# A change to a kernel

A Trainium2 kernel in raw Bass. Each change is traced through the code before it is run; then its result is given, and at the end why.

## The inputs

The reference program's inputs, by name, type and shape:

~~~text
x: float32 [16, 128, 512]
ctx_512: float32 [16, 128, 128]
L0_xattn_q_norm_w: float32 [512]
L0_xattn_k_norm_w: float32 [128]
L0_xattn_w_out: float32 [512, 512]
L0_ffn_w_up_q: int32 [2048, 512]
L0_ffn_w_up_scale: float32 [2048, 8]
L0_ffn_b_up: float32 [2048]
L0_ffn_w_up_lora_a: float32 [512, 16]
L0_ffn_w_up_lora_b: float32 [16, 2048]
L0_ffn_w_down_q: int32 [512, 2048]
L0_ffn_w_down_scale: float32 [512, 32]
L0_ffn_b_down: float32 [512]
L0_ffn_w_down_lora_a: float32 [2048, 16]
L0_ffn_w_down_lora_b: float32 [16, 512]
~~~

## The kernel

This version passes the check below. Parts that the changes do not touch are left out, as marked.

~~~python
from contextlib import ExitStack
import concourse.bass as bass
import numpy as np
from concourse import mybir
F32 = mybir.dt.float32
F32R = mybir.dt.float32r
F16 = mybir.dt.float16
I32 = mybir.dt.int32
ALU = mybir.AluOpType
ACT = mybir.ActivationFunctionType
AXX = mybir.AxisListType.X
P = 128
EPS = 1e-5
SCALE_STEPS = 17
XN_SCALE = 1024.0
W_TOP, A_TOP, X2_TOP = 2.0 ** 13, 2.0 ** 10, 2.0 ** 14
BIG = 1e30
BPB = 4
SLOTS = 32
BASE = (0, 5, 11, 17)
R_STATS, R_CENTRE, R_ROPE = 0, 1, 2
R_KTURN, R_QTURN = 2, 3
R_SCORES = (4, 5, 6, 7)
R_EXP = (5, 6, 7, 8)
R_PROBS = (6, 7, 8, 9)
# ... lines 26 to 32 stand in the diff
    CK = ctx.shape[2]
    HD, NG = 32, 4
    NN = C // HD // NG
    H = wuq.shape[0]
    R = wua.shape[1]
    KC, HC = C // P, H // P
    NBLK = B // BPB
    QB = 64
    SC = float(np.float32(1.0) / np.sqrt(np.float32(HD)))
    assert T == P and CK == P and NBLK == 4 and HC == 16 and KC == 4 and NN == 4
    with ExitStack() as es:
        def sb(name, shape, dt=F32):
            return es.enter_context(nc.sbuf_tensor(name, shape, dt))
        def sem(name):
            return es.enter_context(nc.semaphore(name))
        wu_hi, wu_lo = sb("wu_hi", [P, KC, H], F16), sb("wu_lo", [P, KC, H], F16)
        wd_hi, wd_lo = sb("wd_hi", [P, HC, C], F16), sb("wd_lo", [P, HC, C], F16)
        wo_hi, wo_lo = sb("wo_hi", [P, NN, C], F32R), sb("wo_lo", [P, NN, C], F32R)
# ... lines 51 to 58 left out
        wo_raw = low_area[:, 0:2048].rearrange("p (j c) -> p j c", c=C)
        a_nat = low_area[:, 3072:3072 + (KC + HC) * R]
        a_parts = (low_area[:, 3392:3392 + (KC + HC) * R * 3 // 2].bitcast(F16)
# ... lines 62 to 64 left out
        qw_bc, kw_bc = high_area[:, 2368:2368 + C], high_area[:, 2880:2880 + CK]
        relu = sb("relu", [P, 2, BPB * P])
        R3 = 3 * R
        b_up_in, b_dn_in = high_area[0:R3, 0:H], sb("b_dn_in", [R3, C])
        b_up3 = low_area[0:R3, 2048:3072].bitcast(F16)
        a_dn3 = relu[0:R3].rearrange("p a b -> p (a b)").bitcast(F16)
        a_up3, b_dn3 = sb("a_up3", [R3, C], F16), sb("b_dn3", [R3, C], F16)
# ... lines 72 to 75 left out
        cw, sw = sb("cw", [P, C]), sb("sw", [P, C])
        cwk, swk = sb("cwk", [P, CK]), sb("swk", [P, CK])
        tabs = sb("tabs", [P, 2 * P + 2 * HD])
        ident, mask = tabs[:, 0:P], tabs[:, P:2 * P]
        cos_s, sin_s = tabs[:, 2 * P:2 * P + HD], tabs[:, 2 * P + HD:]
# ... lines 81 to 90 left out
        b_nat = sb("b_nat", [HC, P])
# ... lines 92 to 102 left out
        s_up, s_dn = sb("s_up", [P, HC, C // QB]), sb("s_dn", [P, KC, H // QB])
        b_up = sb("b_up", [P, HC])
        tops, tops_all = sb("tops", [P, 8]), sb("tops_all", [P, 8])
        tmp = sb("tmp", [P, 16])
        kap = sb("kap", [P, 8])
        su, sd = sb("su", [P, 1]), sb("sd", [P, 1])
        def bank(name):
            return es.enter_context(nc.psum_tensor(name, [P, 512], F32))
        ff = [bank("ff0"), bank("ff1")]
        sbk = [bank("sb0"), bank("sb1")]
        tb = [bank("tb0"), bank("tb1")]
        pvb = bank("pvb")
        prb = bank("prb")
        norm_w_in = sem("norm_w_in")
        consts_in, scales_in, wout_in = sem("consts_in"), sem("scales_in"), sem("wout_in")
# ... lines 118 to 122 left out
        y_free = [sem(f"y_free{i}") for i in range(BPB)]
        tops_zero, tops_ready, tops_reduced = sem("tops_zero"), sem("tops_ready"), sem("tops_reduced")
        scale_steps, scales_ready = sem("scale_steps"), sem("scales_ready")
        tables_ready, pool_consts, diag_zero = sem("tables_ready"), sem("pool_consts"), sem("diag_zero")
        bias_scaled = sem("bias_scaled")
        a_high, a_low, b_high, b_low = sem("a_high"), sem("a_low"), sem("b_high"), sem("b_low")
        ident_cast, b_turned = sem("ident_cast"), sem("b_turned")
        a_turned, a_copied = sem("a_turned"), sem("a_copied")
        wo_ordered = sem("wo_ordered")
        wo_turned, wo_high, wo_low = sem("wo_turned"), sem("wo_high"), sem("wo_low")
# ... lines 133 to 152 left out
        wo_nat = y
        def after(eng, s, value):
            if not isinstance(value, int) or value > 0:
                eng.wait_ge(s, value)
        def halves(v, swap):
            v = v.rearrange("p (h s d) -> p h s d", s=2, d=HD // 2)
            return v[:, :, ::-1, :] if swap else v
        def scale_of(t):
            g, j = divmod(t, 4)
            v = s_up[:, t, :] if g < 4 else s_dn[:, j, 8 * (g - 4):8 * (g - 4) + 8]
            return v.unsqueeze(2).broadcast_to([P, 8, QB])
# ... lines 164 to 169 stand in the diff
        def _(sp):
            def load_batch(A, c):
                after(sp, x1_ready, 4 * A - 3 + c)
                sp.dma_start(xt[:, c, :], x[4 * A + c]).then_inc(x_in[c], 16)
                after(sp, heads_out, 4 * A - 3 + c)
                sp.dma_start(kvt[:, c, :], ctx[4 * A + c]).then_inc(kv_in[c], 16)
            def load_group(g):
                if g >= 4:
# ... lines 178 to 196 stand in the diff
            load_batch(0, 3)
            for g in range(4, 8):
                load_group(g)
            with sp.Fori(0, NBLK - 1) as i:
                for c in range(BPB):
                    load_batch(i + 1, c)
        @block.gpsimd
        def _(pool):
            pool.dma_start(b_up_flat, wub.rearrange("r (a c) -> (r a) c", a=P // R)).then_inc(b_flat_in, 16)
# ... lines 206 to 220 stand in the diff
                pool.wait_ge(wq_in[g % 4], 16 * (g // 4 + 1))
                pool.tensor_scalar(v, vi, -7.5, 1.0, ALU.add, ALU.mult).then_inc(deq_g1, 1)
                pool.wait_ge(deq_g1, t // 2 + 1)
# ... lines 224 to 230 stand in the diff
                    p = c % 2
                    if r in R_PROBS:
                        m = r - R_PROBS[0]
                        pool.wait_ge(inv_sums, 4 * (n - 1) + m + 1)
# ... lines 235 to 240 stand in the diff
                    p = c % 2
                    if r == R_STATS:
                        pool.wait_ge(kv_in[c], 16 * A + 16)
                        kv = kvt[:, c, :]
                        after(pool, k_turned, n - 1)
                        pool.tensor_tensor(k_cos[:], kv, cwk[:], ALU.mult).then_inc(k_parts, 1)
                        pool.tensor_tensor(halves(k_sin[:], False), halves(kv, True), halves(swk[:], False),
                                           ALU.mult).then_inc(k_parts, 1)
                        pool.wait_ge(k_parts, 2 * n)
                        pool.tensor_tensor(k_sum[:], k_cos[:], k_sin[:], ALU.add).then_inc(k_summed, 1)
                        pool.wait_ge(norm_args, 2 * n)
                        pool.tensor_tensor(inv[:, p, :], arg[:, p, :], minus_half[:], ALU.pow).then_inc(norms, 1)
                        pool.wait_ge(norms, n)
                        pool.wait_ge(k_summed, n)
                        pool.tensor_tensor(k[:], k_sum[:], inv[:, p, 1:2].broadcast_to([P, CK]), ALU.mult).then_inc(k_ready, 1)
                    if r == R_CENTRE:
                        pool.wait_ge(x_centred, n)
                        pool.tensor_tensor(t_cos[:], xc[:], cw[:], ALU.mult).then_inc(q_cos, 1)
                    if r == R_PROJ:
                        pool.wait_ge(arg2_ready, n)
                        pool.tensor_tensor(inv2[:, p:p + 1], arg2[:, p:p + 1], minus_half[:, 0:1],
                                           ALU.pow).then_inc(norm2, 1)
            def residual(F, c):
# ... lines 264 to 284 stand in the diff
        @block.scalar
        def _(act):
            act.dma_start(tabs[:], tabs_d).then_inc(consts_in, 16)
            act.dma_start(a_nat[:, 0:KC * R].rearrange("p (c r) -> p c r", r=R),
                          wua.rearrange("(c p) r -> p c r", p=P)).then_inc(scales_in, 16)
            act.dma_start(a_nat[:, KC * R:].rearrange("p (c r) -> p c r", r=R),
                          wda.rearrange("(c p) r -> p c r", p=P)).then_inc(scales_in, 16)
            act.dma_start(b_nat[:], bu.rearrange("(c p) -> c p", p=P)).then_inc(scales_in, 16)
            def order_wout():
                act.wait_ge(wout_in, 16)
                for j in range(KC):
                    act.activation(wo_nat[:, j, :].rearrange("p (n g d) -> p n g d", g=NG, d=HD),
                                   wo_raw[:, j, :].rearrange("p (g n d) -> p n g d", g=NG, d=HD),
# ... lines 298 to 313 stand in the diff
                    act.wait_ge(a_turned, i + 1)
                    act.activation(dst, ff[i % 2][0:R3, :].bitcast(F16)[:, 0:n], ACT.Copy).then_inc(a_copied, 1)
            def weights(s):
                act.wait_ge(w_turned, s + 1)
                dst = wu_hi[:, s % 4, 512 * (s // 4):512 * (s // 4) + 512] if s < 16 else wd_hi[:, s - 16, :]
                act.activation(dst, ff[s % 2][:], ACT.Copy).then_inc(w_high, 1)
            def attention(A, s):
                for c in range(BPB):
                    r = s - BASE[c]
                    n = 4 * A + c + 1
                    p = c % 2
                    if r == R_STATS:
                        act.wait_ge(kv_in[c], 16 * A + 16)
                        act.activation(sq_junk[:], kvt[:, c, :], ACT.Square, accum_out=ssq[:, p:p + 1]).then_inc(ctx_sq, 1)
                    if r == R_KTURN:
                        act.wait_ge(k_turned, n)
                        if isinstance(A, int) and c == 0:
                            act.wait_ge(diag_zero, 2)
                        for g in range(NG):
                            d = slice(HD * g, HD * g + HD)
                            last = act.activation(kD_hi[d, g, :], pvb[d, 0:P], ACT.Copy)
                        last.then_inc(k_high, 1)
                    if r == R_QTURN:
                        act.wait_ge(q_turned, n)
                        act.activation(qT_hi[:].rearrange("p n t -> p (n t)"), prb[:], ACT.Copy).then_inc(q_high, 1)
                    if r in R_PT:
                        m = r - R_PT[0]
                        act.wait_ge(probs_turned, 4 * (n - 1) + m + 1)
                        act.activation(prT[:, :, m, :], tb[m % 2][:].rearrange("p (g t) -> p g t", g=NG),
                                       ACT.Copy).then_inc(probsT, 1)
                    if r == R_PV:
                        act.wait_ge(heads_out, n)
                        act.activation(oT_hi[:].rearrange("p n t -> p (n t)"), pvb[:], ACT.Copy).then_inc(o_high, 1)
                    if s == TURN2[c]:
                        act.wait_ge(xn2_turned, n)
                        act.activation(xnT_hi[:, :, P * c:P * c + P], prb[:].rearrange("p (k t) -> p k t", k=KC),
                                       ACT.Copy, scale=XN_SCALE).then_inc(xn_high, 1)
                for c in range(BPB):
                    r = s - BASE[c]
                    n = 4 * A + c + 1
                    p = c % 2
                    if r in R_EXP:
                        m = r - R_EXP[0]
                        act.wait_ge(row_max, 4 * (n - 1) + m + 1)
                        for g in range(NG):
                            j = 4 * m + g
                            last = act.activation(pr[:, m, g, :], pr[:, m, g, :], ACT.Exp,
                                                  bias=nmax[:, p, j:j + 1], scale=-1.0,
                                                  accum_out=rsum[:, p, j:j + 1])
                        last.then_inc(exps, 1)
            def hidden(F, h):
# ... lines 365 to 367 left out
                act.activation(relu[:, h % 2, :], ff[h % 2][:], ACT.Relu, bias=b_up[:, h:h + 1],
                               scale=su[:]).then_inc(relu_done, 1)
                act.wait_ge(relu_done, 16 * F + h + 1)
                act.activation(x2_hi[:, h, :], relu[:, h % 2, :], ACT.Copy).then_inc(x2_high, 1)
            def store(F, t):
                act.wait_ge(down_read, 4 * F + 4 + t + 1)
                act.dma_start(out_v[4 * F + t], y[:, t, :]).then_inc(y_free[t], 16)
            def feed_forward(F, s):
                if 1 <= s <= 16:
                    hidden(F, s - 1)
                if s in (20, 24, 28):
                    store(F, (s - 20) // 4)
            for s in range(SLOTS + LAG + 1):
                if s > LAG:
                    weights(s - LAG - 1)
                if s < SLOTS:
                    attention(0, s)
# ... lines 385 to 397 stand in the diff
                    feed_forward(i, s)
                    attention(i + 1, s)
                store(i, 3)
            for s in range(SLOTS):
                feed_forward(NBLK - 1, s)
            store(NBLK - 1, 3)
            for t in range(BPB):
                act.wait_ge(y_free[t], 16 * NBLK + 16)
        @block.tensor
        def _(pe):
            def turn(dst, src, **kw):
                return pe.matmul(dst, src, ident[0:src.shape[0], 0:src.shape[0]], is_transpose=True, **kw)
            def wout_turn(m):
                if m == 0:
                    pe.wait_ge(consts_in, 16)
                    pe.wait_ge(wo_ordered, KC)
# ... lines 414 to 429 stand in the diff
                                            a_parts[:, b].rearrange("p k r -> p (k r)"), ident16[:])
                    last.then_inc(a_turned, 1)
            def weights(s):
                if s < 2:
                    pe.wait_ge(a_copied, 3)
                elif s < 30:
                    pe.wait_ge(w_low, s - 1)
# ... lines 437 to 452 stand in the diff
                for t in range(4):
                    last = turn(ff[s % 2][:, P * t:P * t + P], stage[:, g % 4, t, P * j:P * j + P],
                                start=False, stop=(t == 3), skip_group_check=True)
                last.then_inc(w_turned, 1)
            def attention(A, s):
                for c in range(BPB):
                    r = s - BASE[c]
                    n = 4 * A + c + 1
                    if r == R_KTURN:
                        pe.wait_ge(k_ready, n)
                        if isinstance(A, int) and c == 0:
                            pe.wait_ge(consts_in, 16)
                        after(pe, o_low, 4 * A + before(PV_AT, s))
                        turn(pvb[:, 0:P], k[:], start=True, stop=True).then_inc(k_turned, 1)
                    if r == R_QTURN:
                        pe.wait_ge(q_ready, n)
                        after(pe, x1_ready, 4 * A + before(PROJ_AT, s))
                        after(pe, xn_low, 4 * A + before(TURN2, s))
                        for m in range(NN):
                            last = turn(prb[:, P * m:P * m + P], q[:, P * m:P * m + P], start=True, stop=True)
                        last.then_inc(q_turned, 1)
                    if r in R_SCORES:
                        m = r - R_SCORES[0]
# ... lines 476 to 481 stand in the diff
                            last = pe.matmul(sbk[m % 2][:], a[:, m, :], b[:].rearrange("p g t -> p (g t)"),
                                             start=(i == 0), stop=(i == 2))
                        last.then_inc(scores, 1)
# ... lines 485 to 492 stand in the diff
                        last.then_inc(probs_turned, 1)
                    if r == R_PV:
                        pe.wait_ge(probsT, 4 * n)
                        after(pe, o_low, n - 1)
                        for g in range(NG):
                            d = slice(HD * g, HD * g + HD)
                            last = pe.matmul(pvb[d, :], kvt[:, c, d], prT[:, g].rearrange("p n t -> p (n t)"),
                                             start=True, stop=True)
                        last.then_inc(heads_out, 1)
                    if r == R_PROJ:
                        pe.wait_ge(o_low, n)
                        after(pe, x1_ready, n - 1)
                        after(pe, xn_low, 4 * A + before(TURN2, s))
                        if isinstance(A, int) and c == 0:
                            pe.wait_ge(wo_low, NN)
                        terms = ((oT_hi, wo_hi), (oT_lo, wo_hi), (oT_hi, wo_lo))
                        for i, (a, b) in enumerate(terms):
                            for m in range(NN):
                                last = pe.matmul(prb[:], a[:, m, :], b[:, m, :],
                                                 start=(i == 0 and m == 0), stop=(i == 2 and m == NN - 1))
                        last.then_inc(projected, 1)
                    if s == TURN2[c]:
# ... lines 515 to 517 left out
                        for m in range(KC):
                            last = turn(prb[:, P * m:P * m + P], xn2[:, c % 2, P * m:P * m + P], start=True, stop=True)
                        last.then_inc(xn2_turned, 1)
            def feed_forward(F, s):
                if s < HC:
# ... lines 523 to 529 left out
                    for m in range(KC):
                        for i, (a, b) in enumerate(terms):
                            last = pe.matmul(ff[s % 2][:], a[:, m, P * s:P * s + P], b[:, m, :],
                                             start=(m == 0 and i == 0), stop=(m == KC - 1 and i == 2))
                    last.then_inc(up_done, 1)
                else:
                    t, part = divmod(s - HC, 4)
# ... lines 537 to 542 left out
                    for h in range(4 * part, 4 * part + 4):
                        if t == 0:
                            pe.wait_ge(x2_low, 16 * F + h + 1)
                        for i, (a, b) in enumerate(terms):
                            last = pe.matmul(ff[t % 2][:], a[:, h, P * t:P * t + P], b[:, h, :],
                                             start=(h == 0 and i == 0), stop=(h == HC - 1 and i == 2))
                    if part == 3:
                        last.then_inc(down_done, 1)
# ... lines 551 to 562 stand in the diff
            pe.wait_ge(w_low, 28)
            pe.wait_ge(down_read, 4)
            with pe.Fori(0, NBLK - 1) as i:
                for s in range(SLOTS):
                    attention(i + 1, s)
                    feed_forward(i, s)
            for s in range(SLOTS):
                feed_forward(NBLK - 1, s)
# ... lines 571 to 580 stand in the diff
                dve.wait_ge(scales_in, 16 * 5)
                dve.wait_ge(b_flat_in, 16 * 2)
                for j, v in enumerate((s_up[:].rearrange("p a b -> p (a b)"), s_dn[:].rearrange("p a b -> p (a b)"),
                                       a_nat[:, 0:KC * R], a_nat[:, KC * R:], b_up_flat, b_dn_flat, b_nat[:])):
                    dve.tensor_reduce(tops[0:v.shape[0], j:j + 1], v, AXX, ALU.max,
                                      apply_absolute_value=True).then_inc(tops_ready, 1)
# ... lines 587 to 629 stand in the diff
                dve.wait_ge(wq_in[g % 4], 16 * (g // 4 + 1))
                dve.scalar_tensor_tensor(stage[:, g % 4, j, :].rearrange("p (b c) -> p b c", c=QB),
                                         stage_i[:, g % 4, j, :].rearrange("p (b c) -> p b c", c=QB), -7.5,
                                         scale_of(t), ALU.add, ALU.mult).then_inc(deq_v, 1)
            def weights(s):
                dve.wait_ge(w_high, s + 1)
                cols = slice(512 * (s // 4), 512 * (s // 4) + 512)
# ... lines 637 to 643 stand in the diff
                    p = c % 2
                    if r in R_PROBS:
# ... lines 646 to 651 stand in the diff
                    p = c % 2
                    if r == R_STATS:
                        dve.wait_ge(x_in[c], 16 * A + 16)
                        dve.bn_stats(stats[:, p, :], xt[:, c, :]).then_inc(x_stats, 1)
                    if r == R_CENTRE:
                        dve.wait_ge(norms, n)
                        after(dve, q_cos, n - 1)
# ... lines 659 to 664 stand in the diff
                        dve.wait_ge(q_cos, n)
                        dve.wait_ge(q_sin, n)
                        after(dve, q_turned, n - 1)
                        dve.tensor_tensor(q[:].rearrange("p (n g d) -> p g n d", g=NG, d=HD),
# ... lines 669 to 674 stand in the diff
                        dve.scalar_tensor_tensor(pr[:, m], sbk[m % 2][:].rearrange("p (g t) -> p g t", g=NG), -SC,
                                                 mask.unsqueeze(1).broadcast_to([P, NG, P]),
                                                 ALU.mult, ALU.add).then_inc(masked, 1)
                        dve.wait_ge(masked, 4 * (n - 1) + m + 1)
                        dve.tensor_reduce(nmax[:, p, 4 * m:4 * m + 4], pr[:, m], AXX, ALU.min).then_inc(row_max, 1)
            def attention_late(A, s):
                for c in range(BPB):
                    r = s - BASE[c]
                    n = 4 * A + c + 1
                    p = c % 2
                    if r == R_STATS:
                        dve.wait_ge(ctx_sq, n)
                        dve.wait_ge(x_stats, n)
                        dve.tensor_scalar(arg[:, p, 1:2], ssq[:, p:p + 1], 1.0 / CK, EPS,
                                          ALU.mult, ALU.add).then_inc(norm_args, 1)
                        dve.bn_aggr(mv[:, p, :], stats[:, p, :]).then_inc(x_moments, 1)
                        dve.wait_ge(x_moments, n)
                        dve.tensor_scalar(arg[:, p, 0:1], mv[:, p, 1:2], 1.0 + EPS, EPS * EPS,
                                          ALU.mult, ALU.add).then_inc(norm_args, 1)
                    if r == R_KTURN:
# ... lines 695 to 697 left out
                        for g in range(NG):
                            d = slice(HD * g, HD * g + HD)
                            last = dve.tensor_tensor(kD_lo[d, g, :], pvb[d, 0:P], kD_hi[d, g, :].bitcast(F32),
# ... lines 701 to 712 left out
                    if r == R_PROJ:
# ... lines 714 to 722 left out
                        dve.tensor_scalar(arg2[:, p:p + 1], mv2[:, p, 1:2], EPS, None, ALU.add).then_inc(arg2_ready, 1)
                    if r == R_NORM2:
                        dve.wait_ge(norm2, n)
                        after(dve, xn2_turned, n - 2)
                        dve.tensor_scalar(xn2[:, p, :], x1[:, c, :], mv2[:, p, 0:1], inv2[:, p:p + 1],
                                          ALU.subtract, ALU.mult).then_inc(xn2_ready, 1)
                    if s == TURN2[c]:
                        dve.wait_ge(xn_high, n)
                        dve.scalar_tensor_tensor(xnT_lo[:, :, P * c:P * c + P], prb[:].rearrange("p (k t) -> p k t", k=KC),
                                                 XN_SCALE, xnT_hi[:, :, P * c:P * c + P],
                                                 ALU.mult, ALU.subtract).then_inc(xn_low, 1)
            def result(F, t):
                dve.wait_ge(down_done, 4 * F + t + 1)
                dve.wait_ge(y_base, 4 * F + t + 1)
                dve.scalar_tensor_tensor(y[:, t, :], ff[t % 2][:], sd[:], y[:, t, :],
                                         ALU.mult, ALU.add).then_inc(down_read, 1)
            def x2_lows(F, s):
                if 1 <= s <= 16:
# ... lines 741 to 767 stand in the diff
                result(i, 3)
            for s in range(SLOTS):
# ... lines 770 to 776 left out
def shape_tables(T=128, HD=32, theta=10000.0):
    f = np.float32
    inv_freq = f(1.0) / np.power(f(theta), np.arange(0, HD, 2, dtype=f) / f(HD)).astype(f)
# ... lines 780 to 799 left out
~~~

## The check

Each version is built for the chip and then run in the instruction-level simulator with its race detector on. The run must end, and the outputs must be finite and agree with the reference within bounds. A version can fail by a data race, a semaphore race, a deadlock, NaN or inf, wrong values, a read of memory that it has not written, or a refusal by the build. The simulator fills memory that was never written with NaN and refuses most reads of bytes that still belong to an earlier tile. The race detector takes semaphore waits and drains, with what follows from them, as order. Queue order serves between TensorE's matmuls and transposes, except in the row-tile case below; on another engine it does not order a compute instruction's write after an earlier compute instruction's read, whatever the distance. It also counts as data races, when nothing orders them, two engines on one PSUM bank and 32-partition quadrant, reads included; two matmuls from different row tiles of one tiling mode into one bank and quadrant; and two Pool instructions in which different Q7 cores both read or both write the same 16 partitions, the cores being counted from each operand's start partition. A wait on an engine's compute instruction covers its earlier compute instructions. Most reads of SBUF or PSUM bytes last written under another tensor's name are refused, padding included.

## Change 1, to the kernel above

~~~diff
--- before.py
+++ after.py
@@ -26,7 +26,9 @@
 R_PT = (7, 8, 9, 10)
 R_PV, R_PROJ, R_NORM2 = 11, 12, 13
 TURN2 = (16, 19, 25, 31)
-LAG = 6
+DEQ_LEAD = 5
+WOUT_AT = 3
+LAG = 3
 def build(nc, x, ctx, qw, kw, wo, wuq, wus, bu, wua, wub, wdq, wds, bd, wda, wdb,
           tabs_d, out):
     B, T, C = x.shape
@@ -164,6 +166,11 @@
         block = es.enter_context(nc.Block())
         def before(slots, s, itself=False):
             return sum(v < s or (itself and v == s) for v in slots)
+        b_pieces = ((b_up3[:, 0:512], b_up_in[:, 0:512], 4), (b_up3[:, 512:], b_up_in[:, 512:], 4),
+                    (b_dn3[:], b_dn_in[:], 5))
+        def tiles_to_dequantise(s):
+            t = s - LAG + DEQ_LEAD
+            return range(DEQ_LEAD - LAG + 2) if s == 1 else range(t, t + 1) if 1 < s and t < SLOTS else ()
         PV_AT = tuple(v + R_PV for v in BASE)
         PROJ_AT = tuple(v + R_PROJ for v in BASE)
         @block.sync
@@ -178,19 +185,19 @@
                     after(sp, w_turned, 4 * (g - 3))
                 src = wuq_v[g] if g < 4 else wdq_v[g - 4]
                 sp.dma_start(stage_i[:, g % 4], src).then_inc(wq_in[g % 4], 16)
+            sp.dma_start(s_up[:], wus.rearrange("(c p) b -> p c b", p=P)).then_inc(scales_in, 16)
+            sp.dma_start(s_dn[:], wds.rearrange("(c p) b -> p c b", p=P)).then_inc(scales_in, 16)
             load_batch(0, 0)
-            for src, dst in ((qw, qw_bc), (kw, kw_bc)):
+            for src, dst in ((kw, kw_bc), (qw, qw_bc)):
                 n = src.shape[0]
                 sp.dma_start(dst, src.rearrange("(a n) -> a n", a=1).broadcast_to([P, n])).then_inc(norm_w_in, 16)
-            sp.dma_start(s_up[:], wus.rearrange("(c p) b -> p c b", p=P)).then_inc(scales_in, 16)
-            sp.dma_start(s_dn[:], wds.rearrange("(c p) b -> p c b", p=P)).then_inc(scales_in, 16)
-            sp.dma_start(wo_raw, wo.rearrange("(j p) c -> p j c", p=P)).then_inc(wout_in, 16)
+            load_group(0)
             load_batch(0, 1)
-            load_group(0)
             for i in range(3):
                 sp.dma_start(b_up_in[R * i:R * i + R], wub).then_inc(b_in, 16)
                 sp.dma_start(b_dn_in[R * i:R * i + R], wdb).then_inc(b_in, 16)
             load_group(1)
+            sp.dma_start(wo_raw, wo.rearrange("(j p) c -> p j c", p=P)).then_inc(wout_in, 16)
             load_batch(0, 2)
             load_group(2)
             load_group(3)
@@ -206,15 +213,12 @@
             pool.dma_start(b_dn_flat, wdb.rearrange("r (a c) -> (r a) c", a=P // R)).then_inc(b_flat_in, 16)
             pool.dma_start(bd_bc[:], bd.rearrange("(a n) -> a n", a=1).broadcast_to([P, C])).then_inc(down_bias_in, 16)
             pool.memset(minus_half[:], -0.5).then_inc(pool_consts, 1)
-            pool.wait_ge(norm_w_in, 16 * 2)
-            pool.wait_ge(consts_in, 16)
-            for dst, w, tab, swap in ((cwk, kw_bc, cos_s, False), (swk, kw_bc, sin_s, True),
-                                      (cw, qw_bc, cos_s, False), (sw, qw_bc, sin_s, True)):
-                n = w.shape[1] // HD
-                pool.tensor_tensor(halves(dst[:], False), halves(w, swap),
-                                   tab.rearrange("p (s d) -> p s d", s=2).unsqueeze(1).broadcast_to([P, n, 2, HD // 2]),
-                                   ALU.mult).then_inc(tables_ready, 1)
-            pool.wait_ge(tables_ready, 4)
+            def rotary_tables(*tables):
+                for dst, w, tab, swap in tables:
+                    n = w.shape[1] // HD
+                    pool.tensor_tensor(halves(dst[:], False), halves(w, swap),
+                                       tab.rearrange("p (s d) -> p s d", s=2).unsqueeze(1).broadcast_to([P, n, 2, HD // 2]),
+                                       ALU.mult).then_inc(tables_ready, 1)
             def dequant(t):
                 g, j = divmod(t, 4)
                 v, vi = stage[:, g % 4, j, :], stage_i[:, g % 4, j, :]
@@ -224,7 +228,7 @@
                 pool.wait_ge(scales_ready, 2)
                 pool.tensor_tensor(v.rearrange("p (b c) -> p b c", c=QB), v.rearrange("p (b c) -> p b c", c=QB),
                                    scale_of(t), ALU.mult).then_inc(deq_g, 1)
-            def attention(A, s):
+            def probabilities(A, s):
                 for c in range(BPB):
                     r = s - BASE[c]
                     n = 4 * A + c + 1
@@ -235,6 +239,7 @@
                         pool.tensor_tensor(pr[:, m], pr[:, m],
                                            rinv[:, p, 4 * m:4 * m + 4].unsqueeze(2).broadcast_to([P, NG, P]),
                                            ALU.mult).then_inc(probs, 1)
+            def attention(A, s):
                 for c in range(BPB):
                     r = s - BASE[c]
                     n = 4 * A + c + 1
@@ -264,21 +269,29 @@
                 pool.wait_ge(x1_ready, 4 * F + c + 1)
                 pool.wait_ge(y_free[c], 16 * F + 16)
                 pool.tensor_tensor(y[:, c, :], x1[:, c, :], bd_bc[:], ALU.add).then_inc(y_base, 1)
+            pool.wait_ge(norm_w_in, 16 * 2)
+            pool.wait_ge(consts_in, 16)
+            rotary_tables((cwk, kw_bc, cos_s, False), (swk, kw_bc, sin_s, True))
+            pool.wait_ge(tables_ready, 2)
             attention(0, 0)
+            pool.wait_ge(tops_ready, 7)
+            pool.partition_all_reduce(tops_all[:], tops[:], P, bass.bass_isa.ReduceOp.max).then_inc(tops_reduced, 1)
+            rotary_tables((cw, qw_bc, cos_s, False), (sw, qw_bc, sin_s, True))
             for t in (kD_hi, kD_lo):
                 pool.memset(t[:].bitcast(F32), 0.0).then_inc(diag_zero, 1)
-            pool.wait_ge(tops_ready, 7)
-            pool.partition_all_reduce(tops_all[:], tops[:], P, bass.bass_isa.ReduceOp.max).then_inc(tops_reduced, 1)
+            pool.wait_ge(tables_ready, 4)
             for s in range(1, SLOTS + LAG):
+                probabilities(0, s)
+                for t in tiles_to_dequantise(s):
+                    if t % 2:
+                        dequant(t)
                 attention(0, s)
-                t = s - LAG + 4
-                if 0 <= t < SLOTS and t % 2:
-                    dequant(t)
             pool.wait_ge(down_bias_in, 16)
             with pool.Fori(0, NBLK - 1) as i:
                 for s in range(SLOTS):
                     if s < BPB:
                         residual(i, s)
+                    probabilities(i + 1, s)
                     attention(i + 1, s)
             for c in range(BPB):
                 residual(NBLK - 1, c)
@@ -298,16 +311,17 @@
                                    ACT.Copy).then_inc(wo_ordered, 1)
             def wout_high(m):
                 act.wait_ge(wo_turned, m + 1)
-                act.activation(wo_hi[:, m, :], ff[m % 2][:], ACT.Copy).then_inc(wo_high, 1)
+                act.activation(wo_hi[:, m, :], tb[m % 2][:], ACT.Copy).then_inc(wo_high, 1)
             def lora_high():
                 act.wait_ge(scale_steps, SCALE_STEPS)
-                for i in (0, 2):
-                    for cols, chunks, kx in ((slice(0, KC * R), slice(0, KC), 2), (slice(KC * R, None), slice(KC, None), 3)):
-                        act.activation(a_parts[:, chunks, i, :], a_nat[:, cols].rearrange("p (c r) -> p c r", r=R),
-                                       ACT.Identity, scale=kap[:, kx:kx + 1]).then_inc(a_high, 1)
+                for cols, chunks, kx in ((slice(0, KC * R), slice(0, KC), 2), (slice(KC * R, None), slice(KC, None), 3)):
+                    src = a_nat[:, cols].rearrange("p (c r) -> p c r", r=R)
+                    act.activation(a_parts[:, chunks, 0:3:2, :],
+                                   src.unsqueeze(2).broadcast_to([P, src.shape[1], 2, R]),
+                                   ACT.Identity, scale=kap[:, kx:kx + 1]).then_inc(a_high, 1)
                 act.wait_ge(b_in, 16 * 6)
-                act.activation(b_up3, b_up_in, ACT.Identity, scale=kap[0:R3, 4:5]).then_inc(b_high, 1)
-                act.activation(b_dn3[:], b_dn_in[:], ACT.Identity, scale=kap[0:R3, 5:6]).then_inc(b_high, 1)
+                for dst, src, kx in b_pieces:
+                    act.activation(dst, src, ACT.Identity, scale=kap[0:R3, kx:kx + 1]).then_inc(b_high, 1)
             def lora_copy():
                 for i, dst in enumerate((a_up3[:], a_dn3[:, 0:1024], a_dn3[:, 1024:2048])):
                     n = 1024 if i else 512
@@ -385,13 +399,13 @@
                 if s == 0:
                     act.wait_ge(consts_in, 16)
                     act.activation(ident16[:], ident, ACT.Copy).then_inc(ident_cast, 1)
+                if s == 1:
+                    lora_high()
+                if s == 2:
+                    lora_copy()
                     order_wout()
-                if 1 <= s <= NN:
-                    wout_high(s - 1)
-                if s == LAG - 3:
-                    lora_high()
-                if s == LAG - 1:
-                    lora_copy()
+                if WOUT_AT < s <= WOUT_AT + NN:
+                    wout_high(s - WOUT_AT - 1)
             act.wait_ge(bias_scaled, 1)
             with act.Fori(0, NBLK - 1) as i:
                 for s in range(SLOTS):
@@ -414,16 +428,14 @@
                 if m >= 2:
                     pe.wait_ge(wo_low, m - 1)
                 for j in range(KC):
-                    last = turn(ff[m % 2][:, P * j:P * j + P], wo_nat[:, j, P * m:P * m + P], start=True, stop=True)
+                    last = turn(tb[m % 2][:, P * j:P * j + P], wo_nat[:, j, P * m:P * m + P], start=True, stop=True)
                 last.then_inc(wo_turned, 1)
             def lora_turn():
                 pe.wait_ge(ident_cast, 1)
-                pe.wait_ge(a_high, 4)
+                pe.wait_ge(a_high, 2)
                 pe.wait_ge(a_low, 2)
                 for i, chunks in enumerate((range(0, 4), range(4, 12), range(12, 20))):
-                    if i < 2:
-                        pe.wait_ge(wo_low, i + 3)
-                    else:
+                    if i == 2:
                         pe.wait_ge(a_copied, 1)
                     for j, b in enumerate(chunks):
                         last = pe.transpose(ff[i % 2][0:R3, 64 * j:64 * j + 64].bitcast(F16),
@@ -437,16 +449,16 @@
                 else:
                     pe.wait_ge(down_read, s - 29)
                 g, j = divmod(s, 4)
-                if s == 0:
-                    pe.wait_ge(b_high, 2)
-                    pe.wait_ge(b_low, 2)
+                if s in (0, 4):
+                    pe.wait_ge(b_high, 1 if s == 0 else 3)
+                    pe.wait_ge(b_low, 1 if s == 0 else 3)
                 if s < 16:
                     a, b = a_up3[:, P * j:P * j + P], b_up3[:, 512 * g:512 * g + 512]
                 else:
                     a, b = a_dn3[:, P * (s - 16):P * (s - 16) + P], b_dn3[:]
                 lora = pe.matmul(ff[s % 2][:], a, b, start=True, stop=False, skip_group_check=True)
-                if s < BPB:
-                    lora.then_inc(y_free[s], 16)
+                if 8 <= s < 8 + BPB:
+                    lora.then_inc(y_free[s - 8], 16)
                 if j == 0:
                     pe.wait_ge(deq_v, 2 * g + 2)
                     pe.wait_ge(deq_g, 2 * g + 2)
@@ -476,6 +488,8 @@
                         if m == 0:
                             pe.wait_ge(q_low, n)
                             pe.wait_ge(k_low, n)
+                            if isinstance(A, int) and c == 0:
+                                pe.wait_ge(bias_scaled, 1)
                         after(pe, masked, 4 * (n - 1) + m - 1)
                         terms = ((qT_hi, kD_hi), (qT_lo, kD_hi), (qT_hi, kD_lo))
                         for i, (a, b) in enumerate(terms):
@@ -485,8 +499,8 @@
                     if r in R_PT:
                         m = r - R_PT[0]
                         pe.wait_ge(probs, 4 * (n - 1) + m + 1)
-                        if isinstance(A, int) and c == 0 and m == 0:
-                            pe.wait_ge(bias_scaled, 1)
+                        if isinstance(A, int) and c == 0 and m < 2:
+                            pe.wait_ge(wo_low, NN - 1 + m)
                         after(pe, probsT, 4 * (n - 1) + m - 1)
                         for g in range(NG):
                             last = turn(tb[m % 2][:, P * g:P * g + P], pr[:, m, g, :], start=True, stop=True)
@@ -551,12 +565,12 @@
             for s in range(SLOTS + LAG):
                 if s < SLOTS:
                     attention(0, s)
-                if s < NN:
-                    wout_turn(s)
-                if s == 2:
+                if WOUT_AT <= s < WOUT_AT + NN:
+                    wout_turn(s - WOUT_AT)
+                if s == 1:
                     pe.wait_ge(scales_in, 16 * 5)
-                    turn(tb[0][:, 0:HC], b_nat[:], start=True, stop=True).then_inc(b_turned, 1)
-                if s == LAG - 2:
+                    turn(sbk[0][:, 0:HC], b_nat[:], start=True, stop=True).then_inc(b_turned, 1)
+                if s == 1:
                     lora_turn()
                 if s >= LAG:
                     weights(s - LAG)
@@ -571,10 +585,11 @@
         @block.vector
         def _(dve):
             step = [0]
-            def link(ins):
+            def link(ins, wait=True):
                 step[0] += 1
                 ins.then_inc(scale_steps, 1)
-                dve.wait_ge(scale_steps, step[0])
+                if wait:
+                    dve.wait_ge(scale_steps, step[0])
             def find_tops():
                 dve.memset(tops[:], 0.0).then_inc(tops_zero, 1)
                 dve.wait_ge(tops_zero, 1)
@@ -587,43 +602,42 @@
             def find_scales():
                 dve.wait_ge(tops_reduced, 1)
                 lora, deq, wtop, wpow, ytop, atop, apow = (tmp[:, 2 * i:2 * i + 2] for i in range(7))
-                link(dve.tensor_tensor(lora, tops_all[:, 2:4], tops_all[:, 4:6], ALU.mult))
-                link(dve.tensor_scalar(deq, tops_all[:, 0:2], 7.5, 1e-30, ALU.mult, ALU.add))
+                link(dve.tensor_tensor(lora, tops_all[:, 2:4], tops_all[:, 4:6], ALU.mult), wait=False)
+                link(dve.tensor_scalar(deq, tops_all[:, 0:2], 7.5, 1e-30, ALU.mult, ALU.add), wait=False)
                 link(dve.tensor_scalar(atop, tops_all[:, 2:4], 1e-30, None, ALU.add))
                 link(dve.scalar_tensor_tensor(wtop, lora, float(R), deq, ALU.mult, ALU.add))
                 link(dve.scalar_tensor_tensor(ytop[:, 0:1], wtop[:, 0:1], float(C), tops_all[:, 6:7], ALU.mult, ALU.add))
-                for dst, src in ((wpow, wtop), (apow, atop), (ytop[:, 1:2], ytop[:, 0:1])):
-                    link(dve.tensor_scalar(dst.bitcast(I32), src.bitcast(I32), 0x7F800000, None, ALU.bitwise_and))
-                link(dve.reciprocal(kap[:, 0:2], wpow))
-                link(dve.reciprocal(kap[:, 2:4], apow))
+                for dst, src, wait in ((wpow, wtop, False), (apow, atop, False), (ytop[:, 1:2], ytop[:, 0:1], True)):
+                    link(dve.tensor_scalar(dst.bitcast(I32), src.bitcast(I32), 0x7F800000, None, ALU.bitwise_and), wait)
+                link(dve.reciprocal(kap[:, 0:2], wpow), wait=False)
+                link(dve.reciprocal(kap[:, 2:4], apow), wait=False)
                 link(dve.reciprocal(kap[:, 6:7], ytop[:, 1:2]))
-                link(dve.tensor_scalar(kap[:, 0:2], kap[:, 0:2], W_TOP, None, ALU.mult))
-                link(dve.tensor_scalar(kap[:, 2:4], kap[:, 2:4], A_TOP, None, ALU.mult))
+                link(dve.tensor_scalar(kap[:, 0:2], kap[:, 0:2], W_TOP, None, ALU.mult), wait=False)
+                link(dve.tensor_scalar(kap[:, 2:4], kap[:, 2:4], A_TOP, None, ALU.mult), wait=False)
                 link(dve.tensor_scalar(kap[:, 6:7], kap[:, 6:7], X2_TOP, None, ALU.mult))
-                link(dve.scalar_tensor_tensor(kap[:, 4:6], kap[:, 0:2], 1.0 / A_TOP, apow, ALU.mult, ALU.mult))
-                link(dve.tensor_scalar(su[:], wpow[:, 0:1], kap[:, 6:7], 1.0 / (W_TOP * XN_SCALE), ALU.mult, ALU.mult))
-                link(dve.tensor_scalar(sd[:], wpow[:, 1:2], ytop[:, 1:2], 1.0 / (W_TOP * X2_TOP), ALU.mult, ALU.mult))
+                link(dve.scalar_tensor_tensor(kap[:, 4:6], kap[:, 0:2], 1.0 / A_TOP, apow, ALU.mult, ALU.mult), wait=False)
+                link(dve.tensor_scalar(su[:], wpow[:, 0:1], kap[:, 6:7], 1.0 / (W_TOP * XN_SCALE), ALU.mult, ALU.mult), wait=False)
+                link(dve.tensor_scalar(sd[:], wpow[:, 1:2], ytop[:, 1:2], 1.0 / (W_TOP * X2_TOP), ALU.mult, ALU.mult), wait=False)
                 for v, kx in ((s_up[:], kap[:, 0:1]), (s_dn[:], kap[:, 1:2])):
                     dve.tensor_scalar(v, v, kx, None, ALU.mult).then_inc(scales_ready, 1)
                 assert step[0] == SCALE_STEPS
                 dve.wait_ge(b_turned, 1)
-                dve.tensor_scalar(b_up[:], tb[0][:, 0:HC], kap[:, 6:7], None, ALU.mult).then_inc(bias_scaled, 1)
+                dve.tensor_scalar(b_up[:], sbk[0][:, 0:HC], kap[:, 6:7], None, ALU.mult).then_inc(bias_scaled, 1)
                 dve.wait_ge(scales_ready, 2)
             def lora_low():
-                dve.wait_ge(a_high, 4)
+                dve.wait_ge(a_high, 2)
                 for cols, chunks, kx in ((slice(0, KC * R), slice(0, KC), 2), (slice(KC * R, None), slice(KC, None), 3)):
                     dve.scalar_tensor_tensor(a_parts[:, chunks, 1, :], a_nat[:, cols].rearrange("p (c r) -> p c r", r=R),
                                              kap[:, kx:kx + 1], a_parts[:, chunks, 0, :],
                                              ALU.mult, ALU.subtract).then_inc(a_low, 1)
-                dve.wait_ge(b_high, 2)
                 rows = slice(2 * R, R3)
-                dve.scalar_tensor_tensor(b_up3[rows], b_up_in[rows], kap[rows, 4:5], b_up3[rows],
-                                         ALU.mult, ALU.subtract).then_inc(b_low, 1)
-                dve.scalar_tensor_tensor(b_dn3[rows], b_dn_in[rows], kap[rows, 5:6], b_dn3[rows],
-                                         ALU.mult, ALU.subtract).then_inc(b_low, 1)
+                for i, (dst, src, kx) in enumerate(b_pieces):
+                    dve.wait_ge(b_high, i + 1)
+                    dve.scalar_tensor_tensor(dst[rows], src[rows], kap[rows, kx:kx + 1], dst[rows],
+                                             ALU.mult, ALU.subtract).then_inc(b_low, 1)
             def wout_low(m):
                 dve.wait_ge(wo_high, m + 1)
-                dve.tensor_tensor(wo_lo[:, m, :], ff[m % 2][:], wo_hi[:, m, :].bitcast(F32),
+                dve.tensor_tensor(wo_lo[:, m, :], tb[m % 2][:], wo_hi[:, m, :].bitcast(F32),
                                   ALU.subtract).then_inc(wo_low, 1)
             def dequant(t):
                 g, j = divmod(t, 4)
@@ -637,7 +651,7 @@
                 hi, lo = ((wu_hi[:, s % 4, cols], wu_lo[:, s % 4, cols]) if s < 16 else
                           (wd_hi[:, s - 16, :], wd_lo[:, s - 16, :]))
                 dve.tensor_tensor(lo, ff[s % 2][:], hi, ALU.subtract).then_inc(w_low if s < 28 else down_read, 1)
-            def attention_early(A, s):
+            def inverse_sums(A, s):
                 for c in range(BPB):
                     r = s - BASE[c]
                     n = 4 * A + c + 1
@@ -646,6 +660,7 @@
                         m = r - R_PROBS[0]
                         dve.wait_ge(exps, 4 * (n - 1) + m + 1)
                         dve.reciprocal(rinv[:, p, 4 * m:4 * m + 4], rsum[:, p, 4 * m:4 * m + 4]).then_inc(inv_sums, 1)
+            def attention_early(A, s):
                 for c in range(BPB):
                     r = s - BASE[c]
                     n = 4 * A + c + 1
@@ -659,6 +674,8 @@
                         dve.tensor_scalar(xc[:], xt[:, c, :], mv[:, p, 0:1], inv[:, p, 0:1],
                                           ALU.subtract, ALU.mult).then_inc(x_centred, 1)
                         dve.wait_ge(x_centred, n)
+                        if isinstance(A, int) and c == 0:
+                            dve.wait_ge(tables_ready, 4)
                         dve.tensor_tensor(halves(t_sin[:], False), halves(xc[:], True), halves(sw[:], False),
                                           ALU.mult).then_inc(q_sin, 1)
                     if r == R_ROPE:
@@ -669,6 +686,10 @@
                                           t_cos[:].rearrange("p (g n d) -> p g n d", g=NG, d=HD),
                                           t_sin[:].rearrange("p (g n d) -> p g n d", g=NG, d=HD),
                                           ALU.add).then_inc(q_ready, 1)
+                for c in range(BPB):
+                    r = s - BASE[c]
+                    n = 4 * A + c + 1
+                    p = c % 2
                     if r in R_SCORES:
                         m = r - R_SCORES[0]
                         dve.wait_ge(scores, 4 * (n - 1) + m + 1)
@@ -741,27 +762,30 @@
                     h = s - 1
                     dve.wait_ge(x2_high, 16 * F + h + 1)
                     dve.tensor_tensor(x2_lo[:, h, :], relu[:, h % 2, :], x2_hi[:, h, :], ALU.subtract).then_inc(x2_low, 1)
-            for s in range(SLOTS + LAG + 1):
+            for s in range(SLOTS + LAG + 2):
+                if s < SLOTS:
+                    inverse_sums(0, s)
+                if s == 1:
+                    find_scales()
+                if s > LAG + 1:
+                    weights(s - LAG - 2)
+                for t in tiles_to_dequantise(s):
+                    if t % 2 == 0:
+                        dequant(t)
                 if s < SLOTS:
                     attention_early(0, s)
                     attention_late(0, s)
                 if s == 0:
                     find_tops()
-                if 1 <= s <= NN:
-                    wout_low(s - 1)
-                if s == LAG - 4:
-                    find_scales()
-                if s == LAG - 3:
+                if s == 1:
                     lora_low()
-                t = s - LAG + 4
-                if 0 <= t < SLOTS and t % 2 == 0:
-                    dequant(t)
-                if s > LAG:
-                    weights(s - LAG - 1)
+                if WOUT_AT < s <= WOUT_AT + NN:
+                    wout_low(s - WOUT_AT - 1)
             with dve.Fori(0, NBLK - 1) as i:
                 for s in range(SLOTS):
                     if s in (20, 24, 28):
                         result(i, (s - 20) // 4)
+                    inverse_sums(i + 1, s)
                     attention_early(i + 1, s)
                     x2_lows(i, s)
                     attention_late(i + 1, s)
~~~

### Trace

1. The diff, hunk by hunk.
- Constants: `LAG` goes 6 to 3; `DEQ_LEAD = 5` and `WOUT_AT = 3` are new.
- Helpers: `b_pieces` splits the b operand in three; `tiles_to_dequantise` is new.
- SP: the `s_up`/`s_dn` loads come first, kw before qw, group 0 earlier, `wo_raw` later.
- Pool: the tables are built in two halves, the all-reduce is earlier, `probabilities` is split off, and dequantising precedes `attention`.
- ACT: `wout_high` reads `tb`; `lora_high` makes 2 a-writes and 3 b-writes. `lora_high` runs at s=1, `lora_copy` and `order_wout` at s=2, `wout_high` at 4..7.
- PE: `wout_turn` goes to `tb` at slots 3..6. The b_nat turn goes to `sbk[0]` at slot 1 and `lora_turn` is at slot 1. `y_free` increments move to weights 8..11, with new waits on `bias_scaled` and `wo_low`.
- DVE: `link` waits less; `find_scales` and `lora_low` run at s=1; `inverse_sums` is split off; weights run one slot later.

2. `tiles_to_dequantise`: s=1 gives `range(4)`, tiles 0..3. s=2 gives t=4, s=14 gives 16, s=29 gives 31, and s=30 gives nothing. Every tile 0..31 occurs once, even ones on DVE and odd ones on Pool. Tile 16 needs group 4, whose load waits `w_turned` 4, given by weights(3) in PE slot 6. That is before slot 14.

3. `find_scales` count: 5 + 3 + 3 + 3 + 3 = 17 = `SCALE_STEPS`. The waits fall after steps 3, 4, 5, 8, 11 and 14. Are steps 15..17 read too early? `s_up` and `s_dn` scale by `kap[:, 0:2]`, finished by step 12 and covered by the wait at 14. `kap[:, 4:6]` is read in `lora_low` after `a_high`, which ACT raises only after `act.wait_ge(scale_steps, SCALE_STEPS)`. That ordering holds, for `sd` as well.

4. `tb` reuse: wout_turn(2) reads wo_low 1 and wout_turn(3) reads wo_low 2. The first probability turns at slots 7 and 8 wait `wo_low` 3 and 4, matching tb[0] (m=2) and tb[1] (m=3). ACT's reads precede through `wo_high`. The `sbk[0]` bias read is covered by the added `bias_scaled` wait at m == 0.

5. `y` holds `wo_nat`, last read by wout_turn(3) in PE slot 6. The `y_free` increments come from weights(8..11), slots 11..14. The Trainium skill's TensorE page says matmuls complete in program order, so these cover the reads.

6. b pieces: s=0 waits for 1 high and 1 low, and weights 0..3 read columns 0:512 only. s=4 waits for 3 of each, before columns 512: and before `b_dn3`. Counts agree.

7. The b_nat turn now runs at PE slot 1: `pe.wait_ge(scales_in, 16 * 5)` and then a matmul that reads `ident`, which lies in `tabs`. What orders the `tabs` load before it? The old `wout_turn(0)` at slot 0 waited `consts_in`; that is now at slot 3, and the KTURN wait is at slot 2. PE slots 0 and 1 of `attention` contain no wait. `scales_in` counts other DMAs, three of them issued after `tabs` on ACT. The Trainium skill's DMA page says completion is not FIFO per issuing engine, though each increment lands after earlier writes of its own SDMA engine, and these 128-partition loads use all 16. So an explicit wait is missing. Whether the detector credits the ordered increments is not settled by the printed lines, so this is a possible race.

8. Now the handshake of `lora_turn` and `lora_copy`. PE slot 1 runs attention(0,1) (nothing), the b_nat turn, then `lora_turn`. It waits `ident_cast` 1 (ACT s=0), `a_high` 2 (ACT s=1) and `a_low` 2 (DVE s=1). Can these be met?
- DVE s=1 needs `tops_reduced`, given by Pool after attention(0,0) and `find_tops` of DVE s=0. It needs `b_turned` from the turn just issued.
- DVE then does dequant(0) and dequant(2), which need only group 0, and attention_early(0,1). That needs `norms` and `tables_ready` 4, which Pool supplies ahead of its loop.
- `lora_low` then raises `a_low` to 2.
All are met.

9. Inside `lora_turn`, i=0 fills ff[0] and raises `a_turned` to 1, and i=1 fills ff[1] and raises it to 2. For i=2 the code runs `pe.wait_ge(a_copied, 1)`. `a_copied` rises only in `lora_copy`, which ACT calls under `if s == 2:`.

10. What stands before `lora_copy` in ACT slot 2? The loop body is `if s > LAG: weights(...)`, then `if s < SLOTS: attention(0, s)`, and only then the `if s == 2:` block. attention(0, 2) has for c=0 r = 2 = `R_KTURN`, so it runs `act.wait_ge(k_turned, n)` with n = 1.

11. Who raises `k_turned`? Only PE's `turn(pvb[:, 0:P], k[:], ...).then_inc(k_turned, 1)` under r == R_KTURN. For c=0, A=0 that is PE slot 2, issued after all of slot 1, including `lora_turn`. So PE in slot 1 waits for `a_copied` ≥ 1, which ACT gives after attention(0, 2). ACT in attention(0, 2) waits for `k_turned` ≥ 1, which PE gives in slot 2. Both values stay at 0.

12. Did the old placement have this cycle? Old `lora_turn` was in PE slot 4 and `lora_copy` in ACT slot 5, after ACT attention(0, 5). At s=5, c=0 has r=5 in `R_EXP` (m=0), needing `row_max` 1 from scores of PE slot 4, issued before `lora_turn`. c=1 has r=0 and needs only its context load. Nothing needed PE slot 5, so that order was live. In slot 2 the same one-slot offset meets `R_KTURN`, which needs PE's same slot.

13. Could any other increment release it? `a_copied` has no other printed source, and `k_turned` has none either. Both engines run their streams in order and no branch skips either wait. DVE and Pool also stop soon in slot 2 or 3 for want of `k_turned` and `q_turned` results.

14. Weighing: the cycle PE `a_copied` → ACT `k_turned` → PE closes on every schedule, at slots 1 and 2, before any output. The missing `consts_in` wait ahead of the slot 1 turn is earlier in the stream but depends on how DMA completion is credited. The forecast is that the kernel hangs, with a race report on `ident` as the lesser alternative.

Verdict before the run: it deadlocks (chance of passing: 3 in 100).

### Result

The version deadlocked.

~~~text
DeadlockException: Deadlock detected!
simulate(): machine quiescent with 25 timeline(s) still parked — deadlock:
  core 0 I-1298: parked on SemWait { wait: SyncWait { sync_type: semaphore, id: 139, ant_name: Some("a_copied"), wait_mode: sem_ge_imm, wait_value: Some(1), wait_reg: None }, receive_overhead_ns: 29 }
  core 0 I-206: parked on SemWait { wait: SyncWait { sync_type: semaphore, id: 163, ant_name: Some("k_turned"), wait_mode: sem_ge_imm, wait_value: Some(1), wait_reg: None }, receive_overhead_ns: 35 }
[cut]
~~~

## Trying a fix

Steps 9 to 11 found it: I-1298 is PE's `a_copied` ≥ 1 wait, I-206 is a `k_turned` ≥ 1 wait; the rest is cut. `lora_copy` must precede ACT's `attention(0, 2)`. The missing `consts_in` wait of step 7 is mended too.

~~~diff
--- before.py
+++ after.py
@@ -402,6 +402,6 @@
                 if s == 1:
                     lora_high()
+                    lora_copy()
                 if s == 2:
-                    lora_copy()
                     order_wout()
                 if WOUT_AT < s <= WOUT_AT + NN:
@@ -569,4 +569,5 @@
                     wout_turn(s - WOUT_AT)
                 if s == 1:
+                    pe.wait_ge(consts_in, 16)
                     pe.wait_ge(scales_in, 16 * 5)
                     turn(sbk[0][:, 0:HC], b_nat[:], start=True, stop=True).then_inc(b_turned, 1)
~~~

In slot 1 ACT raises `a_high` to 2 before `lora_copy`; DVE then raises `a_low` without slot 2 work, PE raises `a_turned`, and ACT answers with `a_copied`. The new `consts_in` wait needs only a DMA issued at the start. No count changes. The remaining risk is a race or stale alias behind the hang, perhaps in left-out lines; the printed handshakes for `tb`, `ff`, `y` and the b pieces hold. Chance of passing: 82 in 100.

The patched version passed the check.

The run confirms that the deadlock is gone and that no race or stale read lay behind it in the simulator; the patched version was not run on a chip. Moving `lora_copy()` from ACT slot 2 to slot 1 cures the fault and keeps the other new slots. The sentence that `lora_copy` must precede ACT's `attention(0, 2)` was too strong: that holds while PE issues the third LoRA turn in slot 1. By the printed code, PE could instead issue that turn after its own `attention(0, 2)`, with `lora_copy()` left in slot 2; this was not run. No run tested the added `consts_in` wait alone.

## Why change 1 failed

The deciding rule comes from the code: each engine's stream meets its waits in order, so two waits form a cycle when the source of each lies behind the other. Before the change ACT's attention work ahead of `lora_copy()` needed from PE only work that PE had issued before `lora_turn()`. A chip would hang too by that logic, since the semaphores can never rise; not run.

The trace in hindsight. The forecast before the first run was right, by the right cause. Steps 9 to 11 decided it and step 12 rightly explained the old order. Step 13 is false in "DVE and Pool also stop soon in slot 2 or 3": Pool has no `k_turned` wait there; its first is `after(pool, k_turned, n - 1)` for c=1 (n=2) in slot 5, and the DVE half rested on left-out lines. Step 7 is false in "these 128-partition loads": of the five `scales_in` loads, `b_nat` is `[HC, P]`, 16 partitions. Step 1's "weights run one slot later" holds only relative to `LAG`: `weights(0)` goes from DVE slot 7 to slot 5. The patched version adds the `consts_in` wait that step 7 found missing, so its pass does not show whether the checker would have reported a race without it; the chip question stays open.

To carry over. When a two-engine handshake is moved to other pipeline slots, list the waits that now stand before the answering call on its engine, and check that none needs something the asking engine issues after its own wait. The same one-slot offset can be live at one slot and a cycle at another.
